# Exp table-preload scratch on the scalar engine and the vector engine's order of work in the first attention trip

A Trainium2 kernel in raw Bass, reviewed for correctness before it was run.

## The reference

~~~python
import numpy as np
import jax
import jax.numpy as jnp
def _softmax(x, axis=-1):
    return jax.nn.softmax(x, axis=axis)
def _gelu(x):
    return jax.nn.gelu(x, approximate=True)
def _silu(x):
    return jax.nn.silu(x)
def _sigmoid(x):
    return jax.nn.sigmoid(x)
def _layernorm(x, axis=-1, eps=1e-05):
    m = jnp.mean(x, axis=axis, keepdims=True)
    v = jnp.var(x, axis=axis, keepdims=True)
    return (x - m) / jnp.sqrt(v + eps)
def _scatter_add(tgt, idx, src, axis=0):
    return tgt.at[idx].add(src)
def _segment_sum(src, seg, n):
    return jax.ops.segment_sum(src, seg, n)
kernel_name = 'mk_xattn_ffn_d1_seqx_r4_89c59a'
def setup_inputs(seed: int=0):
    np.random.seed(seed)
    _w = jnp.asarray
    def _rec_inputs():
        import jax
        import jax.numpy as jnp
        _rk = jax.random.key(seed)
        x = 7.22e-05 + 1 * jax.random.normal(jax.random.fold_in(_rk, 1), (8, 256, 512), jnp.float32)
        _lenS = 256 - jax.random.randint(jax.random.fold_in(_rk, 7), (8,), 0, max(1, 256 // 4) + 1, jnp.int32)
        _lenS2 = 256 - jax.random.randint(jax.random.fold_in(_rk, 8), (8,), 0, max(1, 256 // 4) + 1, jnp.int32)
        _ctx_2048P = jax.random.normal(jax.random.fold_in(_rk, 11), (8, 16, 512), jnp.float32)
        _ctx_2048c = jax.random.dirichlet(jax.random.fold_in(_rk, 511), 0.3 * jnp.ones((16,), jnp.float32), (8, 256))
        _ctx_2048t = jnp.einsum('bsk,bkd->bsd', _ctx_2048c, _ctx_2048P)
        _ctx_2048t = _ctx_2048t * jax.lax.rsqrt(jnp.mean(jnp.square(_ctx_2048t)) + 1e-12) * 0.953939
        ctx_2048 = 4.13588e-05 + 0.999923 * (_ctx_2048t + 0.3 * jax.random.normal(jax.random.fold_in(_rk, 611), (8, 256, 512), jnp.float32))
        _validS = jnp.arange(256)[None, :] < _lenS[:, None]
        _validS2 = jnp.arange(256)[None, :] < _lenS2[:, None]
        _causal = jnp.tril(jnp.ones((256, 256), dtype=bool))
        mask_SxS2_bc0 = jnp.logical_not(jnp.broadcast_to(_validS2[0:1, :], (256, 256)))
        mask_BxS2_bk0 = jnp.logical_not(jnp.broadcast_to(_validS2[:, :], (8, 256)))
        return (x, ctx_2048, mask_SxS2_bc0, mask_BxS2_bk0)
    x, ctx_2048, mask_SxS2_bc0, mask_BxS2_bk0 = _rec_inputs()
    def _L0_xattn_setup():
        import jax, jax.numpy as jnp
        import numpy as np
        B, LQ, LKV = (4, 256, 256)
        HID, H, G = (512, 32, 8)
        HD = HID // H
        HPG = H // G
        key = jax.random.key(seed)
        ks = jax.random.split(key, 10)
        s = 0.02
        inp = {'X': jax.random.normal(ks[0], (B, LQ, HID), jnp.float32), 'encoder_output': jax.random.normal(ks[1], (B, LKV, HID), jnp.float32), 'causal_mask': jnp.triu(jnp.ones((LQ, LKV), bool), 1), 'padding_mask': jnp.zeros((B, LKV), bool).at[B // 2:, LKV - LKV // 4:].set(True), 'Wq': jax.random.normal(ks[2], (HID, HID), jnp.float32) * s, 'bq': jnp.zeros((HID,), jnp.float32), 'Wk': jax.random.normal(ks[3], (G * HD, HID), jnp.float32) * s, 'bk': jnp.zeros((G * HD,), jnp.float32), 'Wv': jax.random.normal(ks[4], (G * HD, HID), jnp.float32) * s, 'bv': jnp.zeros((G * HD,), jnp.float32), 'Wo': jax.random.normal(ks[5], (HID, HID), jnp.float32) * s, 'bo': jnp.zeros((HID,), jnp.float32)}
        return inp
    _L0_xattn_all = _L0_xattn_setup()
    _L0_xattn_in = {k: v for k, v in _L0_xattn_all.items() if k in ('Wq', 'bq', 'Wk', 'bk', 'Wv', 'bv', 'Wo', 'bo')}
    del _L0_xattn_all
    def _L0_ffn_setup():
        import jax, jax.numpy as jnp
        import numpy as np
        EPS = 1e-05
        def rms_norm(x):
            return x * jax.lax.rsqrt(jnp.mean(x * x, axis=-1, keepdims=True) + EPS)
        def act_quant(x):
            scale = 127.0 / jnp.clip(jnp.max(jnp.abs(x), axis=-1, keepdims=True), 1e-05)
            q = jnp.clip(jnp.round(x * scale), -128.0, 127.0) / scale
            return x + jax.lax.stop_gradient(q - x)
        def weight_quant(w):
            scale = 1.0 / jnp.clip(jnp.mean(jnp.abs(w)), 1e-05)
            q = jnp.clip(jnp.round(w * scale), -1.0, 1.0) / scale
            return w + jax.lax.stop_gradient(q - w)
        def bitlinear158(x, w, b):
            xq = act_quant(rms_norm(x))
            wq = weight_quant(w)
            return jnp.einsum('bsd,od->bso', xq, wq) + b
        def layer_norm(x, g, b):
            mu = jnp.mean(x, axis=-1, keepdims=True)
            var = jnp.mean((x - mu) ** 2, axis=-1, keepdims=True)
            return (x - mu) * jax.lax.rsqrt(var + EPS) * g + b
        key = jax.random.key(seed)
        ks = jax.random.split(key, 3)
        d, inner = (512, 2048)
        x = jax.random.normal(ks[0], (4, 512, d), dtype=jnp.float32)
        w1 = jax.random.normal(ks[1], (inner, d), dtype=jnp.float32) * 0.02
        b1 = jnp.zeros((inner,), jnp.float32)
        ln_g = jnp.ones((inner,), jnp.float32)
        ln_b = jnp.zeros((inner,), jnp.float32)
        w2 = jax.random.normal(ks[2], (d, inner), dtype=jnp.float32) * 0.02
        b2 = jnp.zeros((d,), jnp.float32)
        return {'x': x, 'w1': w1, 'b1': b1, 'ln_g': ln_g, 'ln_b': ln_b, 'w2': w2, 'b2': b2}
    _L0_ffn_all = _L0_ffn_setup()
    _L0_ffn_in = {k: v for k, v in _L0_ffn_all.items() if k in ('w1', 'b1', 'ln_g', 'ln_b', 'w2', 'b2')}
    del _L0_ffn_all
    return {'x': x, 'ctx_2048': ctx_2048, 'mask_SxS2_bc0': mask_SxS2_bc0, 'mask_BxS2_bk0': mask_BxS2_bk0, 'L0_xattn_Wq': _L0_xattn_in['Wq'], 'L0_xattn_bq': _L0_xattn_in['bq'], 'L0_xattn_Wk': _L0_xattn_in['Wk'], 'L0_xattn_bk': _L0_xattn_in['bk'], 'L0_xattn_Wv': _L0_xattn_in['Wv'], 'L0_xattn_bv': _L0_xattn_in['bv'], 'L0_xattn_Wo': _L0_xattn_in['Wo'], 'L0_xattn_bo': _L0_xattn_in['bo'], 'L0_ffn_w1': _L0_ffn_in['w1'], 'L0_ffn_b1': _L0_ffn_in['b1'], 'L0_ffn_ln_g': _L0_ffn_in['ln_g'], 'L0_ffn_ln_b': _L0_ffn_in['ln_b'], 'L0_ffn_w2': _L0_ffn_in['w2'], 'L0_ffn_b2': _L0_ffn_in['b2']}
def reference(x, ctx_2048, mask_SxS2_bc0, mask_BxS2_bk0, L0_xattn_Wq, L0_xattn_bq, L0_xattn_Wk, L0_xattn_bk, L0_xattn_Wv, L0_xattn_bv, L0_xattn_Wo, L0_xattn_bo, L0_ffn_w1, L0_ffn_b1, L0_ffn_ln_g, L0_ffn_ln_b, L0_ffn_w2, L0_ffn_b2):
    import jax
    import jax.numpy as jnp
    def _L0_xattn_ref(X, encoder_output, causal_mask, padding_mask, Wq, bq, Wk, bk, Wv, bv, Wo, bo):
        import jax, jax.numpy as jnp
        import numpy as np
        B, LQ, LKV = (4, 256, 256)
        HID, H, G = (512, 32, 8)
        HD = HID // H
        HPG = H // G
        b = X.shape[0]
        q = X @ Wq.T + bq
        k = encoder_output @ Wk.T + bk
        v = encoder_output @ Wv.T + bv
        q = q.reshape(b, LQ, G, HPG, HD).transpose(0, 2, 3, 1, 4)
        k = k.reshape(b, LKV, G, HD).transpose(0, 2, 1, 3)
        v = v.reshape(b, LKV, G, HD).transpose(0, 2, 1, 3)
        scores = jnp.einsum('bgrqd,bgkd->bgrqk', q, k) / jnp.sqrt(jnp.float32(HD))
        scores = jnp.where(causal_mask[None, None, None, :, :], -jnp.inf, scores)
        scores = jnp.where(padding_mask[:, None, None, None, :], -jnp.inf, scores)
        w = jax.nn.softmax(scores, axis=-1)
        out = jnp.einsum('bgrqk,bgkd->bgrqd', w, v)
        out = out.reshape(b, H, LQ, HD).transpose(0, 2, 1, 3).reshape(b, LQ, HID)
        return out @ Wo.T + bo
    def _L0_ffn_ref(x, w1, b1, ln_g, ln_b, w2, b2):
        import jax, jax.numpy as jnp
        import numpy as np
        EPS = 1e-05
        def rms_norm(x):
            return x * jax.lax.rsqrt(jnp.mean(x * x, axis=-1, keepdims=True) + EPS)
        def act_quant(x):
            scale = 127.0 / jnp.clip(jnp.max(jnp.abs(x), axis=-1, keepdims=True), 1e-05)
            q = jnp.clip(jnp.round(x * scale), -128.0, 127.0) / scale
            return x + jax.lax.stop_gradient(q - x)
        def weight_quant(w):
            scale = 1.0 / jnp.clip(jnp.mean(jnp.abs(w)), 1e-05)
            q = jnp.clip(jnp.round(w * scale), -1.0, 1.0) / scale
            return w + jax.lax.stop_gradient(q - w)
        def bitlinear158(x, w, b):
            xq = act_quant(rms_norm(x))
            wq = weight_quant(w)
            return jnp.einsum('bsd,od->bso', xq, wq) + b
        def layer_norm(x, g, b):
            mu = jnp.mean(x, axis=-1, keepdims=True)
            var = jnp.mean((x - mu) ** 2, axis=-1, keepdims=True)
            return (x - mu) * jax.lax.rsqrt(var + EPS) * g + b
        h = jax.nn.silu(bitlinear158(x, w1, b1))
        h = jax.nn.gelu(h, approximate=False)
        h = layer_norm(h, ln_g, ln_b)
        return bitlinear158(h, w2, b2)
    x = x + _L0_xattn_ref(_layernorm(x, axis=-1), ctx_2048, mask_SxS2_bc0, mask_BxS2_bk0, L0_xattn_Wq, L0_xattn_bq, L0_xattn_Wk, L0_xattn_bk, L0_xattn_Wv, L0_xattn_bv, L0_xattn_Wo, L0_xattn_bo)
    x = x + _L0_ffn_ref(_layernorm(x, axis=-1), L0_ffn_w1, L0_ffn_b1, L0_ffn_ln_g, L0_ffn_ln_b, L0_ffn_w2, L0_ffn_b2)
    return x
_drawn_inputs = setup_inputs
def setup_inputs(seed=0):
    import zlib
    import numpy as np
    out = dict(_drawn_inputs(seed))
    spreads = {'L0_xattn_bq': (0.0, 0.601),
     'L0_xattn_bk': (0.0, 0.8),
     'L0_xattn_bv': (0.0, 0.1),
     'L0_xattn_bo': (0.0, 0.1),
     'L0_ffn_b1': (0.0, 0.1),
     'L0_ffn_ln_g': (1.0, 0.2),
     'L0_ffn_ln_b': (0.0, 0.1),
     'L0_ffn_b2': (0.0, 0.1)}
    factors = {'L0_xattn_Wq': 3.478, 'L0_xattn_Wk': 3.467}
    for name, (base, spread) in spreads.items():
        noise = np.random.default_rng([zlib.crc32(name.encode()), seed]).standard_normal(out[name].shape)
        drawn = base * np.exp(spread * noise) if base else spread * noise
        out[name] = jnp.asarray(drawn.astype(out[name].dtype))
    for name, factor in factors.items():
        out[name] = (out[name] * factor).astype(out[name].dtype)
    return out
~~~

## The kernel before

This version produced NaN or inf:

~~~text
NonfiniteError: dt.float32@table_call_set:[[1, 128], [1, 1]]_acted has 128 nonfinite elements, 100%
~~~

Parts that the change does not touch are left out, as marked.

~~~python
from contextlib import ExitStack
import concourse.bass as bass
from concourse import mybir
ALU = mybir.AluOpType
ACT = mybir.ActivationFunctionType
AX = mybir.AxisListType
F32 = mybir.dt.float32
BF16 = mybir.dt.bfloat16
U8 = mybir.dt.uint8
I32 = mybir.dt.int32
P = 128
B, T, D = 8, 256, 512
TT = T // P
H, G, HD = 32, 8, 16
R = H // G
KD = D // P
INNER = 2048
KI = INNER // P
NC = INNER // 512
TERMS = [(0, 0), (0, 1), (0, 2), (1, 0), (1, 1), (2, 0)]
ROWS_SPLIT = len(TERMS) * HD
ROW_MASK = ROWS_SPLIT
ROW_MAX = ROWS_SPLIT + 1
ROWS_1 = ROWS_SPLIT + 1
ROWS_2 = ROWS_SPLIT + 4
BIG = 1e30
MAGIC = 1.5 * 2.0 ** 23
EPS = 1e-5
QMIN = 1e-5
PT_SLOTS = 4
ROW_LOADS = 7
CONSTANTS = {"-1/2": -0.5, "-1": -1.0, "eps": EPS, "127": 127.0, "1": 1.0, "1/inner": 1.0 / INNER,
             "-1/inner": -1.0 / INNER}
def wait_for(eng, sem, value):
    if isinstance(value, int) and value <= 0:
        return
    eng.wait_ge(sem, value)
def build(nc, x, ctxT, mask_q, mask_k, mask_row0, pad, wq, wkv, wo, bq, bk, bv, bo,
          w1, b1, ln_g, ln_b, w2, b2, out):
    with ExitStack() as ctx:
        def sb(name, shape, dt=F32):
            return ctx.enter_context(nc.sbuf_tensor(name, shape, dt))
        def ps(name, shape, dt=F32):
            return ctx.enter_context(nc.psum_tensor(name, shape, dt))
        def sem(name):
            return ctx.enter_context(nc.semaphore(name))
        wq_sb = sb("wq_sb", [P, KD, D])
        wkv_sb = sb("wkv_sb", [P, KD, 2 * P])
        wo_sb = sb("wo_sb", [P, R, D])
        w1t = sb("w1t", [P, KD, INNER], BF16)
        w2t = sb("w2t", [P, KI, D], BF16)
        bq_sb = sb("bq_sb", [P, R])
        bq_scaled = sb("bq_scaled", [P, R])
        bk_sb = sb("bk_sb", [P, 1])
        bv_bc = sb("bv_bc", [P, P])
        bo_bc = sb("bo_bc", [P, D])
        b2_bc = sb("b2_bc", [P, D])
        b1_rows = sb("b1_rows", [P, INNER], BF16)
        g_bc = sb("g_bc", [P, INNER])
        b_bc = sb("b_bc", [P, INNER])
        ident = sb("ident", [P, P])
        identb = sb("identb", [P, P], BF16)
        ones = sb("ones", [P, P])
        mneg_q = sb("mneg_q", [P, TT, T], BF16)
        mneg_k = sb("mneg_k", [P, TT, T], BF16)
        const = sb("const", [P, len(CONSTANTS)])
        wz = sb("wz", [P, 2])
        table_call = sb("table_call", [P, 1])
        carrier = sb("carrier", [P, 1])
        wscale = sb("wscale", [P, 2])
        winv = sb("winv", [P, 2])
        flag_f = sb("flag_f", [P, 2])
        flag_i = sb("flag_i", [P, 1], I32)
        x_sb = sb("x_sb", [P, TT, D])
        xb_sb = sb("xb_sb", [P, TT, D])
        ctx_sb = sb("ctx_sb", [P, KD, T])
        xnT = sb("xnT", [P, KD, T])
        qk = sb("qk", [P, R + 1, T])
        part = sb("part", [P, 3, R + 1, T], BF16)
        Q = sb("Q", [P, G, R, T], BF16)
        K = sb("K", [P, G, T], BF16)
        v_sb = sb("v_sb", [P, TT, P])
        vaug = sb("vaug", [P, TT, G, 2 * HD])
        negm = sb("negm", [P, TT, H])
        probe = sb("probe", [P, TT, H])
        mrest = sb("mrest", [P, TT, H])
        mpart = sb("mpart", [P, TT, 3, H], BF16)
        mT = sb("mT", [3 * H, T], BF16)
        PT = sb("PT", [P, PT_SLOTS, R, T])
        o_raw = sb("o_raw", [P, 4, T])
        num = sb("num", [P, 4, T])
        rec = sb("rec", [P, 4, T])
        denc = sb("denc", [P, 2, 32])
        ln1 = sb("ln1", [P, TT, 6])
        mv1 = sb("mv1", [P, TT, 2])
        rs1 = sb("rs1", [P, TT, 2])
        x1 = sb("x1", [P, TT, D])
        x1b = sb("x1b", [P, TT, D])
        hn = rec[:].rearrange("p g t -> p (g t)").rearrange("p (t n) -> p t n", t=TT)
        xq = sb("xq", [P, TT, D], BF16)
        xqT = sb("xqT", [P, KD, T], BF16)
        inv6 = sb("inv6", [P, TT, P], BF16)
        inv6T = sb("inv6T", [P, T], BF16)
        work = sb("work", [P, 8192])
        h = work[:, 0:TT * INNER].rearrange("p (t n) -> p t n", t=TT)
        hqT = work[:, 4096:6144].bitcast(BF16).rearrange("p (k t) -> p k t", k=KI)
        hq = work[:, 6144:8192].bitcast(BF16).rearrange("p (t n) -> p t n", t=TT)
        ln2 = sb("ln2", [P, TT, 6])
        mv2 = sb("mv2", [P, TT, 2])
        s2 = sb("s2", [P, 10, TT])
        st = sb("st", [P, 5, TT])
        s3 = sb("s3", [P, 8, TT])
        z2 = sb("z2", [P, TT])
        masks_u8 = xqT[:].rearrange("p k t -> p (k t)").bitcast(U8)
        mq_u8 = masks_u8[:, 0:2 * T].rearrange("p (t n) -> p t n", t=TT)
        mk_u8 = masks_u8[:, 2 * T:4 * T].rearrange("p (t n) -> p t n", t=TT)
        m0_u8 = masks_u8[:, 4 * T:5 * T]
        pad_u8 = masks_u8[0:B, 5 * T:6 * T]
        dcol = sb("dcol", [P, 1])
        wsum_c = sb("wsum_c", [P, 2, 16])
        wsum = sb("wsum", [P, 2])
        mdiff = x1b[:, 0, :].rearrange("p (t n) -> p t n", t=TT)
        negf = x1b[0:B, 1, 0:T]
        negk = x1[:, :, :].rearrange("p t n -> p (t n)").bitcast(BF16)[0:B, :].rearrange(
            "p (g n) -> p g n", g=G)
        b1_in = o_raw[:, 0, 0:16]
        b1_rest = o_raw[:, 1, 0:16]
        b1_part = o_raw[:, 2, 0:24].bitcast(BF16).rearrange("p (c n) -> p c n", c=3)
        S0 = ps("S0", [P, R, T])
        S1 = ps("S1", [P, R, T])
        PV = ps("PV", [P, R, T])
        ST = [S0, S1]
        RING_1 = [S0, S1, PV]
        FF = ps("FF", [P, 2, 512])
        PVw = PV[:, :, :].rearrange("p r t -> p (r t)")
        FFw = FF[:, :, :].rearrange("p r t -> p (r t)")
        FFr = FFw.rearrange("p (r t) -> p r t", r=R)
        q_d = nc.dram_tensor("q_d", (3, HD, G, R * T), BF16, kind="Internal").ap()
        k_d = nc.dram_tensor("k_d", (3, HD, G, T), BF16, kind="Internal").ap()
        m_d = nc.dram_tensor("m_d", (3, H * T), BF16, kind="Internal").ap()
        neg_d = nc.dram_tensor("neg_d", (B, G * T), BF16, kind="Internal").ap()
        b1_d = nc.dram_tensor("b1_d", (3, INNER), BF16, kind="Internal").ap()
        o_d = nc.dram_tensor("o_d", (2, P, 4 * T), F32, kind="Internal").ap()
        rec_d = nc.dram_tensor("rec_d", (2, R, 4 * T), F32, kind="Internal").ap()
        names = """w_kv w_q w_bias w_masks w_one w_two w_b1 c_ident c_table c_ones c_identb c_row c_vones c_const
        c_zero k_dif k_dcol k_flagp k_flag k_flag2 k_neg k_negd k_mneg k_flagi k_bq k_b1 k_b1d k_b1r
        w_chunk w_z carried w_sum w_tot w_mean w_inv w_step w1_done w2_done
        x_in ctx_in xr_in xb_made ln1_st ln1_mv ln1_ve ln1_rs xn_made xnT_ps xnT_made
        kv_ps k_made v_made v_placed q_ps q_made p1_made r1_made p2_made p3_made q0_out q1_out q2_out k0_out k1_out k2_out rows_in0 rows_in1
        s1_ps max_made m_a m_b m_c m_d1 m_e m_f mT_ps mT_made m_out m_in
        s2_ps pt_made pv_made o_made o_out num_in den_in denr rec_out rec_in on_made wo_ps x1_made
        ln2_st ln2_mv x1b_made a_1 a_2 a_3 a_4 a_5 a_6 hn_made amax_made b_1 b_2 b_3 b_4 b_5 b_6 b_7 b_8 b_9
        xq_a xqT_ps inv_ps xqT_made inv_made f1_ps silu_made gelu_made mu_made sqd_made
        e_1 e_2 e_3 g_made y_made sq_made hmax_made
        d_1 d_2 d_3 d_4 d_5 d_6 d_7 d_8 hs_made hq_made hqT_ps hqT_made f2_ps
        out_made out_stored""".split()
        S = {n: sem(n) for n in names}
        block = ctx.enter_context(nc.Block())
        def over_batches(eng, body):
            def valid(b):
                return b if 0 <= b < B else None
            for n in range(-1, 3):
                body(valid(n), valid(n + 1), valid(n - 1), valid(n - 2))
            with eng.Fori(3, B - 1) as n:
                body(n, n + 1, n - 1, n - 2)
            for n in range(B - 1, B + 2):
                body(valid(n), valid(n + 1), valid(n - 1), valid(n - 2))
        def at_start(b):
            return isinstance(b, int) and b == 0
        @block.sync
        def _(sp):
            sp.dma_start(x_sb[:], x[0]).then_inc(S["x_in"], 16)
            sp.dma_start(wkv_sb[:], wkv).then_inc(S["w_kv"], 16)
            sp.dma_start(ctx_sb[:], ctxT[0]).then_inc(S["ctx_in"], 16)
            sp.dma_start(wq_sb[:], wq).then_inc(S["w_q"], 16)
            sp.dma_start(bq_sb[:], bq).then_inc(S["w_bias"], 16)
            sp.dma_start(bk_sb[:], bk).then_inc(S["w_bias"], 16)
            sp.dma_start(bv_bc[:], bv.partition_broadcast(P)).then_inc(S["w_bias"], 16)
# ... lines 179 to 631 left out
                        scores_2(c, 2 * g, masked)
                        scores_2(c, 2 * g + 1, masked)
                        if g > 0:
                            values(c, g - 1)
                    if f is not None and g == 6:
                        turn_xq(f, a)
                    if t is not None and g == 7:
                        turn_hq(t, 0, f)
                        turn_hq(t, 1, f)
                if c is not None:
                    values(c, G - 1)
                if t is not None:
                    turn_hq(t, 2, f)
                    turn_hq(t, 3, f)
                if at_start(c):
                    weight_sum(1)
                for n in range(16):
                    if a is not None:
                        scores_1(a, n, masked)
                    if f is not None and n < 8:
                        layer_1(f, n, t)
                    if t is not None and n >= 8:
                        layer_2(t, n - 8, f)
            def first_body():
                project_kv(0)
                turn_x(0)
                project_q(0)
                mask_flag()
                pe.wait_ge(S["k_flagi"], 1)
                general = pe.value_load(flag_i[0:1, 0:1], min_val=0, max_val=1)
                pe.wait_ge(S["c_identb"], 1)
                pe.wait_ge(S["q_made"], 4)
                weight_sum(0)
                with pe.If(general):
                    for n in range(16):
                        scores_1(0, n, True)
                with pe.Else():
                    for n in range(16):
                        scores_1(0, n, False)
                return general
            general = []
            def body(c, a, f, t):
                if at_start(a):
                    general.append(first_body())
                elif c is None and a is None:
                    body_of(c, a, f, t, False)
                else:
                    with pe.If(general[0]):
                        body_of(c, a, f, t, True)
                    with pe.Else():
                        body_of(c, a, f, t, False)
            over_batches(pe, body)
        @block.scalar
        def _(act):
            act.wait_ge(S["c_table"], 1)
            def turned_x(a):
                act.wait_ge(S["xnT_ps"], a + 1)
                act.copy(xnT[:].rearrange("p k t -> p (k t)"), FFw).then_inc(S["xnT_made"], 1)
            def queries(a):
                act.wait_ge(S["q_ps"], a + 1)
                if at_start(a):
                    act.wait_ge(S["k_bq"], 1)
                wait_for(act, S["p3_made"], a)
                for r in range(R):
                    act.activation(qk[:, r, :], FFr[:, r, :], ACT.Identity, bias=bq_scaled[:, r:r + 1],
                                   scale=0.25).then_inc(S["q_made"], 1)
            def exps(c, n):
                act.wait_ge(S["s2_ps"], 16 * c + n + 1)
                wait_for(act, S["pv_made"], 8 * c + (n - PT_SLOTS) // TT + 1)
                act.activation(PT[:, n % PT_SLOTS, :, :], ST[n % 2][:], ACT.Exp).then_inc(S["pt_made"], 1)
            def values_out(c):
                act.wait_ge(S["pv_made"], 8 * c + 8)
                act.wait_ge(S["o_out"], 16 * (2 * c + 1))
                act.copy(o_raw[:].rearrange("p g t -> p (g t)"), PVw).then_inc(S["o_made"], 1)
            def silu(f, n):
                t, c = n // NC, n % NC
                act.wait_ge(S["f1_ps"], 8 * f + n + 1)
                if n == 0:
                    act.wait_ge(S["b_4"], f + 1)
                    if at_start(f):
                        act.wait_ge(S["w2_done"], 1)
                    else:
                        act.wait_ge(S["hq_made"], 2 * f)
                act.activation(h[:, t, c * 512:(c + 1) * 512], FF[:, n % 2, :], ACT.Silu,
                               scale=s2[:, 7, t:t + 1]).then_inc(S["silu_made"], 1)
            def gelu(f, t):
                act.wait_ge(S["silu_made"], 8 * f + 4 * t + 4)
                if t == 0:
                    wait_for(act, S["e_3"], f)
                act.activation(h[:, t, :], h[:, t, :], ACT.Gelu, accum_out=st[:, 0, t:t + 1]
                               ).then_inc(S["gelu_made"], 1)
            def deviations(f, t):
                act.wait_ge(S["mu_made"], 2 * f + t + 1)
                wait_for(act, S["hqT_ps"], 4 * f)
                act.activation(hq[:, t, :], h[:, t, :], ACT.Square, bias=st[:, 1, t:t + 1],
                               accum_out=st[:, 2, t:t + 1]).then_inc(S["sqd_made"], 1)
            def squares(t, tok):
                act.wait_ge(S["y_made"], 2 * t + tok + 1)
                if tok == 0:
                    wait_for(act, S["d_1"], 2 * t)
                act.activation(hq[:, tok, :], h[:, tok, :], ACT.Square, accum_out=s3[:, 2, tok:tok + 1]
                               ).then_inc(S["sq_made"], 1)
            def body(c, a, f, t):
                if t is not None:
                    squares(t, 0)
                if a is not None:
                    turned_x(a)
                if t is not None:
                    squares(t, 1)
                if c is not None:
                    act.activation(table_call[:], table_call[:], ACT.Exp)
                for n in range(16):
                    if c is not None:
                        exps(c, n)
                    if a is not None and n == 0:
                        queries(a)
                if c is not None:
                    values_out(c)
                if f is not None:
                    for n in range(8):
                        silu(f, n)
                    gelu(f, 0)
                    gelu(f, 1)
                    deviations(f, 0)
                    deviations(f, 1)
            over_batches(act, body)
        @block.vector
        def _(dve):
            dve.memset(ones[:], 1.0).then_inc(S["c_ones"], 1)
            dve.memset(table_call[:], 0.0).then_inc(S["c_table"], 1)
            def masks():
                dve.wait_ge(S["w_masks"], 64)
                dve.tensor_tensor(mdiff, mq_u8, m0_u8.unsqueeze(1).broadcast_to([P, TT, T]),
                                  ALU.not_equal).then_inc(S["k_dif"], 1)
                dve.wait_ge(S["k_dif"], 1)
                dve.tensor_reduce(dcol[:], mdiff, AX.XY, ALU.max).then_inc(S["k_dcol"], 1)
                dve.tensor_scalar(mneg_q[:], mq_u8, -BIG, None, ALU.mult).then_inc(S["k_mneg"], 1)
                dve.tensor_scalar(mneg_k[:], mk_u8, -BIG, None, ALU.mult).then_inc(S["k_mneg"], 1)
                dve.wait_ge(S["c_ident"], 2)
                dve.tensor_copy(identb[:], ident[:]).then_inc(S["c_identb"], 1)
                dve.wait_ge(S["w_b1"], 16)
                dve.tensor_copy(b1_part[:, 0, :], b1_in).then_inc(S["k_b1"], 1)
                dve.wait_ge(S["k_b1"], 1)
                dve.tensor_tensor(b1_rest, b1_in, b1_part[:, 0, :], ALU.subtract).then_inc(S["k_dif"], 1)
                dve.wait_ge(S["k_dif"], 2)
                dve.tensor_copy(b1_part[:, 1, :], b1_rest).then_inc(S["k_b1"], 1)
                dve.wait_ge(S["k_b1"], 2)
                dve.tensor_tensor(b1_part[:, 2, :], b1_rest, b1_part[:, 1, :], ALU.subtract
                                  ).then_inc(S["k_b1"], 1)
            def key_masks():
                dve.wait_ge(S["k_flagp"], 1)
                dve.tensor_scalar(flag_f[:, 0:1], PV[:, 0, 0:1], 0.5, None, ALU.is_gt).then_inc(S["k_flag"], 1)
                dve.wait_ge(S["k_flag"], 1)
                dve.tensor_scalar(flag_f[:, 1:2], flag_f[:, 0:1], -1.0, 1.0, ALU.mult, ALU.add
                                  ).then_inc(S["k_flag"], 1)
                dve.wait_ge(S["k_flag"], 2)
                dve.scalar_tensor_tensor(out=negf, in0=m0_u8[0:B, :], scalar=flag_f[0:B, 1:2], in1=pad_u8,
                                         op0=ALU.mult, op1=ALU.add).then_inc(S["k_flag2"], 1)
                dve.wait_ge(S["k_flag2"], 1)
                dve.tensor_scalar(negk, negf.unsqueeze(1).broadcast_to([B, G, T]), -BIG, None, ALU.mult
                                  ).then_inc(S["k_neg"], 1)
                dve.tensor_copy(flag_i[:], flag_f[:, 0:1]).then_inc(S["k_flagi"], 1)
            def weight_abs_sum(n):
                dve.wait_ge(S["w_chunk"], 16 * n + 16)
                dve.tensor_reduce(wsum_c[:, n, :], work[:].rearrange("p (c n) -> p c n", c=16), AX.X,
                                  ALU.add, apply_absolute_value=True).then_inc(S["w_mean"], 1)
                dve.wait_ge(S["w_mean"], 3 * n + 1)
                dve.tensor_reduce(wsum[:, n:n + 1], wsum_c[:, n, :], AX.X, ALU.add).then_inc(S["w_sum"], 1)
            def weight_scale(n):
                dve.wait_ge(S["w_tot"], n + 1)
                dve.tensor_scalar(wscale[:, n:n + 1], FF[:, 1, n:n + 1], 1.0 / (D * INNER), QMIN,
                                  ALU.mult, ALU.max).then_inc(S["w_mean"], 2)
                dve.wait_ge(S["w_mean"], 3 * n + 3)
                dve.tensor_scalar(wz[:, n:n + 1], wscale[:, n:n + 1], 1.0 / 127.0, None, ALU.mult
                                  ).then_inc(S["w_z"], 1)
                dve.reciprocal(winv[:, n:n + 1], wscale[:, n:n + 1]).then_inc(S["w_inv"], 1)
            def quantise_weight(n, target, done):
                dve.wait_ge(S["w_inv"], n + 1)
                dve.tensor_scalar(work[:], work[:], winv[:, n:n + 1], 1.0, ALU.mult, ALU.min
                                  ).then_inc(S["w_step"], 1)
                dve.wait_ge(S["w_step"], 2 * n + 1)
                dve.tensor_scalar(work[:], work[:], -1.0, MAGIC, ALU.max, ALU.add).then_inc(S["w_step"], 1)
                dve.wait_ge(S["w_step"], 2 * n + 2)
                dve.tensor_scalar(target, work[:], MAGIC, None, ALU.subtract).then_inc(S[done], 1)
            def carry():
                dve.memset(carrier[:], 0.0).then_inc(S["carried"], 1)
            def norm_1(a):
                dve.wait_ge(S["x_in"], 16 * a + 16)
                for t in range(TT):
                    dve.bn_stats(ln1[:, t, :], x_sb[:, t, :]).then_inc(S["ln1_st"], 1)
                dve.wait_ge(S["ln1_st"], 2 * a + 2)
                carry()
                for t in range(TT):
                    dve.bn_aggr(mv1[:, t, :], ln1[:, t, :]).then_inc(S["ln1_mv"], 1)
            def norm_1_apply(a):
                dve.wait_ge(S["ln1_rs"], a + 1)
                for t in range(TT):
                    dve.tensor_scalar(x_sb[:, t, :], x_sb[:, t, :], mv1[:, t, 0:1], rs1[:, t, 1:2],
                                      ALU.subtract, ALU.mult).then_inc(S["xn_made"], 1)
            def keys_and_values(a):
                dve.wait_ge(S["kv_ps"], a + 1)
                if at_start(a):
                    dve.wait_ge(S["w_bias"], 48)
                dve.tensor_scalar(qk[:, R, :], FFw[:, 0:T], bk_sb[:, 0:1], None, ALU.add
                                  ).then_inc(S["k_made"], 1)
            def values_in(a):
                wait_for(dve, S["v_placed"], a)
                dve.tensor_tensor(v_sb[:], FFw[:, 512:512 + TT * P].rearrange("p (t n) -> p t n", t=TT),
                                  bv_bc[:].unsqueeze(1).broadcast_to([P, TT, P]), ALU.add
                                  ).then_inc(S["v_made"], 1)
            def values_placed(a):
                dve.wait_ge(S["v_made"], a + 1)
                if at_start(a):
                    dve.wait_ge(S["c_vones"], 1)
                wait_for(dve, S["pv_made"], 8 * a)
                dve.tensor_scalar(vaug[:, :, :, 0:HD], v_sb[:].rearrange("p t (g d) -> p t g d", g=G),
                                  1.0, None, ALU.mult).then_inc(S["v_placed"], 1)
            def split(a):
                dve.wait_ge(S["q_made"], 4 * a + 4)
                for n in range(3):
                    wait_for(dve, S[f"q{n}_out"], 16 * a)
# ... lines 853 to 861 left out
                dve.tensor_tensor(part[:, 2, :, :], qk[:], part[:, 1, :, :], ALU.subtract
                                  ).then_inc(S["p3_made"], 1)
            def first_values_out(c):
                dve.wait_ge(S["pv_made"], 8 * c + 4)
                wait_for(dve, S["o_out"], 32 * c)
# ... lines 867 to 908 left out
                                      ALU.subtract, ALU.mult).then_inc(S["hn_made"], 1)
                dve.wait_ge(S["hn_made"], 2 * f + 2)
                dve.tensor_reduce(s2[:, 4, :], hn, AX.X, ALU.max, apply_absolute_value=True
                                  ).then_inc(S["amax_made"], 1)
                dve.wait_ge(S["amax_made"], f + 1)
                wait_for(dve, S["b_4"], f)
                dve.tensor_scalar(s2[:, 5, :], s2[:, 4, :], QMIN, None, ALU.max).then_inc(S["b_1"], 1)
            def quantise_1(f):
                dve.wait_ge(S["b_3"], f + 1)
                for t in range(TT):
                    dve.tensor_scalar(hn[:, t, :], hn[:, t, :], s2[:, 6, t:t + 1], MAGIC,
                                      ALU.mult, ALU.add).then_inc(S["xq_a"], 1)
                dve.wait_ge(S["xq_a"], 3 * f + 2)
                wait_for(dve, S["xqT_ps"], f)
                dve.tensor_scalar(xq[:], hn, MAGIC, None, ALU.subtract).then_inc(S["xq_a"], 1)
            def turn_1(f):
                dve.wait_ge(S["xqT_ps"], f + 1)
                wait_for(dve, S["f1_ps"], 8 * f)
                dve.tensor_scalar(xqT[:].rearrange("p k t -> p (k t)"), FF[:, 0, :].bitcast(BF16),
                                  127.0, -128.0, ALU.min, ALU.max).then_inc(S["xqT_made"], 1)
                dve.wait_ge(S["inv_ps"], f + 1)
                dve.tensor_copy(inv6T[:], FF[:, 1, 0:T // 2].bitcast(BF16)).then_inc(S["inv_made"], 1)
            def gain(t, tok):
                dve.wait_ge(S["sqd_made"], 2 * t + tok + 1)
                dve.scalar_tensor_tensor(out=h[:, tok, :], in0=h[:, tok, :], scalar=st[:, 1, tok:tok + 1],
                                         in1=g_bc[:], op0=ALU.add, op1=ALU.mult).then_inc(S["g_made"], 1)
            def shift(t, tok):
                dve.wait_ge(S["e_3"], t + 1)
                dve.wait_ge(S["g_made"], 2 * t + tok + 1)
                dve.scalar_tensor_tensor(out=h[:, tok, :], in0=h[:, tok, :], scalar=st[:, 4, tok:tok + 1],
                                         in1=b_bc[:], op0=ALU.mult, op1=ALU.add).then_inc(S["y_made"], 1)
            def maximum_2(t, tok):
                dve.wait_ge(S["y_made"], 2 * t + tok + 1)
                if tok == 0:
                    wait_for(dve, S["d_3"], t)
                dve.tensor_reduce(s3[:, 3, tok:tok + 1], h[:, tok, :], AX.X, ALU.max,
                                  apply_absolute_value=True).then_inc(S["hmax_made"], 1)
            def clip_2(t):
                dve.wait_ge(S["d_3"], t + 1)
                dve.tensor_scalar(s3[:, 6, :], s3[:, 6, :], QMIN, None, ALU.max).then_inc(S["d_4"], 1)
            def scale_2(t):
                dve.wait_ge(S["d_7"], t + 1)
                for tok in range(TT):
                    dve.tensor_scalar(h[:, tok, :], h[:, tok, :], s3[:, 1, tok:tok + 1], MAGIC,
                                      ALU.mult, ALU.add).then_inc(S["hs_made"], 1)
            def round_2(t):
                for tok in range(TT):
                    dve.wait_ge(S["hs_made"], 2 * t + tok + 1)
                    dve.tensor_scalar(hq[:, tok, :], h[:, tok, :], MAGIC, None, ALU.subtract
                                      ).then_inc(S["hq_made"], 1)
            def turn_2(t, n):
                tok, half = n // 2, n % 2
                dve.wait_ge(S["hqT_ps"], 4 * t + n + 1)
                wait_for(dve, S["f2_ps"], 2 * t)
                dve.tensor_scalar(hqT[:, 8 * half:8 * half + 8, tok * P:(tok + 1) * P],
                                  FF[:, n % 2, :].bitcast(BF16).rearrange("p (k t) -> p k t", k=8),
                                  127.0, -128.0, ALU.min, ALU.max).then_inc(S["hqT_made"], 1)
            def residual_2(t, tok):
                if tok == 0:
                    dve.wait_ge(S["d_8"], t + 1)
                    dve.wait_ge(S["x1b_made"], t + 1)
                dve.wait_ge(S["f2_ps"], 2 * t + tok + 1)
                dve.scalar_tensor_tensor(out=x1b[:, tok, :], in0=FF[:, tok, :], scalar=z2[:, tok:tok + 1],
                                         in1=x1b[:, tok, :], op0=ALU.mult, op1=ALU.add
                                         ).then_inc(S["out_made"], 1)
            def body(c, a, f, t):
                if c is not None:
                    no_key(c)
                if a is not None:
                    norm_1(a)
                if t is not None:
                    gain(t, 0)
                if c is not None:
                    max_rows(c)
                if a is not None:
                    norm_1_apply(a)
                if at_start(a):
                    dve.wait_ge(S["w_bias"], 48)
                    dve.tensor_scalar(bq_scaled[:], bq_sb[:], 0.25, None, ALU.mult).then_inc(S["k_bq"], 1)
                if t is not None:
                    shift(t, 0)
                if a is not None:
                    keys_and_values(a)
                    values_in(a)
                if at_start(a):
                    masks()
                if at_start(c):
                    quantise_weight(0, w1t[:].rearrange("p k n -> p (k n)"), "w1_done")
                if f is not None:
                    residual_1(f, 0)
                if t is not None:
                    gain(t, 1)
                if f is not None:
                    residual_1(f, 1)
                if t is not None:
                    shift(t, 1)
                    maximum_2(t, 0)
                    maximum_2(t, 1)
                if f is not None:
                    norm_2(f)
                if at_start(f):
                    quantise_weight(1, w2t[:].rearrange("p k n -> p (k n)"), "w2_done")
                if t is not None:
                    clip_2(t)
                if a is not None:
                    split(a)
                if f is not None:
                    norm_2_apply(f)
                if t is not None:
                    scale_2(t)
                if at_start(c):
                    weight_abs_sum(1)
                if c is not None:
                    first_values_out(c)
                if t is not None:
                    round_2(t)
                if f is not None:
                    quantise_1(f)
                if f is not None:
                    turn_1(f)
                if t is not None:
                    for n in range(4):
                        turn_2(t, n)
                if at_start(a):
                    key_masks()
                    weight_abs_sum(0)
                    weight_scale(0)
                if at_start(c):
                    weight_scale(1)
                for n in range(16):
                    if a is not None:
                        maximum(a, n)
                    if a is not None and n == 1:
                        values_placed(a)
                    if t is not None and n in (11, 15):
                        residual_2(t, (n - 11) // 4)
                    if c is not None and n == 6:
                        reciprocal(c)
                    if c is not None and n == 12:
                        divide(c)
            over_batches(dve, body)
_INPUTS = ["x", "ctxT", "mask_q", "mask_k", "mask_row0", "pad", "wq", "wkv", "wo", "bq", "bk", "bv", "bo",
           "w1", "b1", "ln_g", "ln_b", "w2", "b2"]
def _layouts(x, ctx_2048, mask_SxS2_bc0, mask_BxS2_bk0, L0_xattn_Wq, L0_xattn_bq, L0_xattn_Wk,
             L0_xattn_bk, L0_xattn_Wv, L0_xattn_bv, L0_xattn_Wo, L0_xattn_bo, L0_ffn_w1, L0_ffn_b1,
             L0_ffn_ln_g, L0_ffn_ln_b, L0_ffn_w2, L0_ffn_b2):
    import numpy as np
    mask = np.asarray(mask_SxS2_bc0)
    wk, wv = np.asarray(L0_xattn_Wk), np.asarray(L0_xattn_Wv)
    return {
        "x": np.asarray(x).reshape(B, TT, P, D).transpose(0, 2, 1, 3),
        "ctxT": np.asarray(ctx_2048).transpose(0, 2, 1).reshape(B, KD, P, T).transpose(0, 2, 1, 3),
        "mask_q": mask.reshape(TT, P, T).transpose(1, 0, 2),
        "mask_k": mask.T.reshape(TT, P, T).transpose(1, 0, 2),
        "mask_row0": mask[0:1, :],
        "pad": np.asarray(mask_BxS2_bk0),
        "wq": np.asarray(L0_xattn_Wq).reshape(G, R, HD, KD, P).transpose(4, 3, 1, 0, 2).reshape(P, KD, D),
        "wkv": np.concatenate([wk, wv]).reshape(2 * P, KD, P).transpose(2, 1, 0),
        "wo": np.asarray(L0_xattn_Wo).reshape(D, 2, 4, R, HD).transpose(1, 3, 4, 2, 0).reshape(P, 4, D),
        "bq": np.asarray(L0_xattn_bq).reshape(G, R, HD).transpose(0, 2, 1).reshape(P, R),
        "bk": np.asarray(L0_xattn_bk).reshape(P, 1),
        "bv": np.asarray(L0_xattn_bv).reshape(1, P),
        "bo": np.asarray(L0_xattn_bo).reshape(1, D),
        "w1": np.asarray(L0_ffn_w1).reshape(INNER, KD, P).transpose(2, 1, 0).reshape(P, KD * INNER),
        "b1": np.asarray(L0_ffn_b1).reshape(1, INNER),
        "ln_g": np.asarray(L0_ffn_ln_g).reshape(1, INNER),
        "ln_b": np.asarray(L0_ffn_ln_b).reshape(1, INNER),
        "w2": np.asarray(L0_ffn_w2).reshape(D, KI, P).transpose(2, 1, 0).reshape(P, KI * D),
        "b2": np.asarray(L0_ffn_b2).reshape(1, D),
    }
def kernel(**inputs):
    import numpy as np
    import concourse.bacc as bacc
    from concourse.bass_utils import run_bass_kernel_spmd
    nc = bacc.Bacc("TRN2", target_bir_lowering=False, num_devices=1)
    laid = _layouts(**inputs)
    arrays, args = {}, {}
    for name in _INPUTS:
        a = np.ascontiguousarray(laid[name])
        arrays[f"in_{name}"] = a
        args[name] = nc.dram_tensor(f"in_{name}", a.shape, mybir.dt.from_np(a.dtype), kind="ExternalInput").ap()
    args["out"] = nc.dram_tensor("out_0", (B, P, TT, D), F32, kind="ExternalOutput").ap()
    build(nc, **args)
    result = run_bass_kernel_spmd(nc, [arrays], core_ids=[0])
    got = result.results[0]["out_0"]
    return np.asarray(got).reshape(B, P, TT, D).transpose(0, 2, 1, 3).reshape(B, T, D)
~~~

## The change

The dummy `Exp` exists to bring the exponential's table set in before the real `exps` of a batch arrive. It now reads a fixed zero in column 0 of `table_call` and writes its unused result to column 1, so every batch evaluates exp(0). On the vector engine, batch 0's `first_values_out` moves ahead of `weight_abs_sum(1)`. The tensor engine can then continue its value products without waiting for the second FFN weight to arrive and be summed.

~~~diff
--- before.py
+++ after.py
@@ -64,9 +64,9 @@
         mneg_q = sb("mneg_q", [P, TT, T], BF16)
         mneg_k = sb("mneg_k", [P, TT, T], BF16)
         const = sb("const", [P, len(CONSTANTS)])
         wz = sb("wz", [P, 2])
-        table_call = sb("table_call", [P, 1])
+        table_call = sb("table_call", [P, 2])
         carrier = sb("carrier", [P, 1])
         wscale = sb("wscale", [P, 2])
         winv = sb("winv", [P, 2])
         flag_f = sb("flag_f", [P, 2])
@@ -738,9 +738,9 @@
                     turned_x(a)
                 if t is not None:
                     squares(t, 1)
                 if c is not None:
-                    act.activation(table_call[:], table_call[:], ACT.Exp)
+                    act.activation(table_call[:, 1:2], table_call[:, 0:1], ACT.Exp)
                 for n in range(16):
                     if c is not None:
                         exps(c, n)
                     if a is not None and n == 0:
@@ -1015,12 +1015,12 @@
                 if f is not None:
                     norm_2_apply(f)
                 if t is not None:
                     scale_2(t)
+                if c is not None:
+                    first_values_out(c)
                 if at_start(c):
                     weight_abs_sum(1)
-                if c is not None:
-                    first_values_out(c)
                 if t is not None:
                     round_2(t)
                 if f is not None:
                     quantise_1(f)
~~~

## The check

The check is the build for the chip, then a run in the instruction-level simulator with its race detector on. The run must end, and the outputs must be finite and agree with the reference within bounds. The ways it can end:

A. it passes
B. a data race: two accesses to the same memory (SBUF, PSUM or DRAM) that nothing orders, a PSUM bank conflict among them
C. a semaphore race: a wait that different increments can meet, or an increment or clear that is not ordered with a wait and can change what the wait sees
D. deadlock or hang: instructions wait on each other for ever, whether the build finds the cycle, the simulator stops, or the run times out
E. NaN or inf turns up in an output or on the way
F. wrong values: finite, but they differ from the reference by more than the check allows
G. a read of memory that was never written or still holds another tile's data, or an access out of bounds
H. the build refuses the kernel: no space, an operand or instruction that the hardware rules do not allow, or a check of the builder such as low-precision accumulation
I. the chip stops the program with an error

## The review, before the run

**The earlier failure.** The old call was in place. From the memset's 0 its results run 1, 2.718, 15.15, about 3.8e6, then overflow on the fifth call. That is c = 4, the second trip of `Fori(3, B - 1)`, which matches the report of 128 nonfinite elements. The new call reads `table_call[:, 0:1]`, which nothing writes after `dve.memset(table_call[:], 0.0)`. Each of the eight calls gives 1.0, so that source of inf is closed.

**Initialisation and order of `table_call`.** The memset covers both columns, and ACT starts with `act.wait_ge(S["c_table"], 1)`. Column 1 is only ever written afterwards, and only by ACT. Successive writes carry no `then_inc`. Between two of them, however, ACT runs sixteen `exps`, whose waits on `pv_made` need PE to have consumed later ACT results. The old version had this write-after-write and a read-after-write on top. It ran calls c = 0 to 3 and stopped on a value at c = 4, so a race report here is unlikely.

**Space.** Summing the declared tiles gives about 211 to 212 KB per partition against the about 208 KiB (about 213 KB) the Trainium skill's SBUF page leaves usable. That is tight, but the tile grows by only 4 bytes. Shapes of both operands are [128, 1], as before.

**The move, which matters only at c = 0.** For c > 0 `at_start(c)` is false and the order is unchanged. At c = 0, a = 1 with f and t absent, DVE now runs `split(1)`, `first_values_out(0)`, `weight_abs_sum(1)`, `weight_scale(1)`.

- Deadlock: `first_values_out(0)` waits for `pv_made` ≥ 4, which PE reaches at g = 4. PE asks for the second weight total only in `weight_sum(1)`, after `values(c, G - 1)`, so nothing before the fourth product needs `weight_abs_sum(1)`. The `o_out` wait is 32·0 and is skipped. The second weight's load cannot need `first_values_out(0)`, because the old order waited for that load first.
- Counts: `w_mean` stands at 3 after weight 0. The reduce makes 4 (wait 3·1+1 = 4) and the scale adds 2, making 6 (wait 6). `w_chunk` waits for 32 and `w_sum` reaches 2. None of these changes.
- FF bank: `weight_sum(1)` writes FF after the readers of batch 1's projections. `values_in(1)` and `split(1)`, the latter with `q_made` ≥ 8, still precede `weight_abs_sum(1)` on DVE, so `w_sum` still carries that order.
- `work`: rewriting it waits on quantisation of the first weight, and the reduce waits on `w_chunk`. The copy out of PV does not touch it.
- PV: the copy waits for the fourth product as in every other batch. ACT's second copy still waits for `o_out` ≥ 16.

**Least trusted place.** `o_raw` also holds `b1_in`, `b1_rest` and `b1_part`, and `b1_part` leaves by DMA under `k_b1d`. `first_values_out(0)` may be the first writer over it. Previously the wait for `w_chunk` ≥ 32 stood in front of that write. If the order with the bias store came only through the queue that loads the second weight, the move would expose a race. The tail of `first_values_out` and the DMA queues are not shown. Two things speak for safety. A dedicated `k_b1d` semaphore exists. Also `pv_made` ≥ 4 lies far downstream of `masks()`, behind batch 0's row stores, row loads, scores and exponentials.

**Numerics and the tail.** No arithmetic that reaches an output changes. The old run stopped at n = 4, so trips n = 5 and 6 and the tail n = 7, 8, 9 have no evidence from it. They use the same bodies with absent stages as None, and the per-batch wait formulas shown are consistent there. The table preload adds no operand dependency to the real `exps`.

Chances: A 0.79, B 0.07, C 0.02, D 0.03, E 0.02, F 0.04, G 0.01, H 0.01, I 0.01.
Forecast: A.

## The result

The version passed the check.

## Why

**The feedback is gone.** The old call read and wrote `table_call[:]`. From the memset's 0 its results are 1, then about 2.718, 15.15 and 3.8e6, and the fifth exponential overflows float32.

The calls run once for each batch c. The static trips before the loop give c = 0, 1 and 2, and `Fori(3, B - 1)` begins at c = 3. The fifth call is therefore c = 4, the loop's second trip. The earlier report names this tile's activation result and all 128 partitions, which fits. It prints no trip, so c = 4 is counted from the code.

The new line is `act.activation(table_call[:, 1:2], table_call[:, 0:1], ACT.Exp)`. In the code shown, only `dve.memset(table_call[:], 0.0)` writes column 0, and ACT waits for it at `act.wait_ge(S["c_table"], 1)`. All eight calls therefore compute exp(0). The passing run, finite to the end, decides this point.

Two slips would have broken it (not run). Reading column 1 as well would restore the growth. Keeping the shape `[P, 1]` with the slice `1:2` would address a column the tile does not have.

**Column 1.** Only ACT writes it after the memset, and no visible line reads it. Separating the columns also removes each call's read of the result of the one before; the repeated write to the same column remains. The race detector accepted the repeated writes. The old run can be used for them only as far as it went before stopping on the value.

**The moved copy at c = 0.** On DVE the code order is now `split(1)`, `first_values_out(0)`, `weight_abs_sum(1)` and, later, `weight_scale(1)`. On PE, `weight_sum(1)` stands after `values(c, G - 1)`. In the lines shown, the copy asks for `pv_made` ≥ 4, and its `o_out` wait is for 0, which `wait_for` skips. The first four products need nothing from the second weight's sum in either visible order.

The opposite slip would be to put `weight_scale(1)` before `first_values_out(0)`. DVE would then wait for the second `w_tot`, which PE gives only after all eight products. If PE's fifth product waits for the copy out of PV, as reuse of that buffer suggests, each would wait for the other (not run; PE's wait is in lines left out).

**Counts.** `w_mean` goes 1, 3, 4, 6 and is awaited at 1, 3, 4, 6. The two weight reductions, and the two scalings, keep their own order. The move changes no increment and no wait value.

**`o_raw`.** It first holds `b1_in`, `b1_rest` and `b1_part`, and the copy of batch 0, to judge by its `o_out` wait and by ACT's `values_out` (its own write is in lines left out), now overwrites it without DVE first waiting for `w_chunk` ≥ 32. The pass shows that the bias store is still ordered before that overwrite. Which line does it is not visible.

**Not settled.** No run has only one of the two edits, so the move's own effect is unknown. The old order got past c = 0 if the counted trip is right, so nothing shows that the move was needed for correctness. Any gain in time is not run.

## On a chip

The pass does not show whether the dummy `Exp` hides a table load in practice: the Trainium skill's page on ScalarE activation LUTs puts a switch of set at about 2.7 µs, and no timing is shown here. The same page measures `Exp` off by up to 165 ULP for inputs in [1, 2); no chip run is shown.

## The review in hindsight

The forecast was right. The deciding step was to iterate the old in-place call by hand, land on the fifth value, match that to the 128 nonfinite elements, and then confirm that nothing writes column 0 after the memset. The check that `weight_sum(1)` follows `values(c, G - 1)` closed the deadlock that the move could have made through the second weight's total.

Two arguments were weaker than they read. "The old run stopped at n = 4" is stated as a fact, yet the report gives no trip; it is a count from the code. And "so a race report here is unlikely" rests on the old version having run several trips, which says nothing of the trips after its stop. The order argued from the sixteen `exps` was the better support.

Naming `o_raw` as the least trusted place was sound: the batch 0 copy that appears to overwrite the bias staging there lost a wait in front of it, and the line that protects it is not visible.

## What to carry to other kernels

A dummy instruction issued for its side effect still computes a value, and one that reads its own output is a recurrence: work out its results over every trip, including the trips of a runtime loop. Give it a constant input and a separate output. When a step moves ahead of a wait, list each buffer it overwrites and find what orders the earlier readers without that wait; then check that the other engines need nothing that now comes later before they signal what the moved step waits for.
